# A change to a kernel

A Trainium2 kernel in raw Bass. Each change is traced through the code before it is run; then its result is given, and at the end why.

## The inputs

The reference program's inputs, by name, type and shape:

~~~text
L0_attn_x: float32 [8, 1024, 256]
L0_attn_Mq: float32 [256, 512]
L0_attn_Mk: float32 [256, 512]
L0_attn_Mv: float32 [256, 256]
L0_ffn_w_gate: float32 [704, 256]
L0_ffn_w_up: float32 [704, 256]
L0_ffn_w_down: float32 [256, 704]
L1_attn_w_qkv: float32 [256, 768]
L1_attn_b_qkv: float32 [768]
L1_attn_g_q: float32 [16]
L1_attn_be_q: float32 [16]
L1_attn_g_k: float32 [16]
L1_attn_be_k: float32 [16]
L1_attn_w_proj: float32 [256, 256]
L1_attn_b_proj: float32 [256]
L1_ffn_W: float32 [256, 256]
L1_ffn_b: float32 [256]
L1_ffn_R: float32 [8, 256]
L1_ffn_A: float32 [8, 16, 256]
L1_ffn_B: float32 [8, 256, 16]
~~~

## The kernel

This version passes the check below. Parts that the changes do not touch are left out, as marked.

~~~python
from collections import namedtuple
from contextlib import ExitStack
import numpy as np
import concourse.bass as bass
from concourse import mybir
F32 = mybir.dt.float32
F16 = mybir.dt.float16
I32 = mybir.dt.int32
U32 = mybir.dt.uint32
ALU = mybir.AluOpType
ACT = mybir.ActivationFunctionType
AXX = mybir.AxisListType.X
NB = 8
NT = 8
D = 256
FI = 704
FH = FI // 2
EPS = 1e-5
# ... lines 19 to 23 left out
Use = namedtuple("Use", "bank n mid")
def weave(*lanes):
    at = [[next(g), k, g] for k, g in enumerate(lanes)]
# ... lines 27 to 33 left out
def build(nc, a, out):
    with ExitStack() as ctx:
        def sb(name, shape, dt=F32):
            return ctx.enter_context(nc.sbuf_tensor(name, shape, dt))
        def sem(name):
            return ctx.enter_context(nc.semaphore(name))
# ... lines 40 to 50 left out
        bproj = sb("bproj", [128, 256])
        bmoe = sb("bmoe", [128, 256])
# ... lines 53 to 57 left out
        flag = sb("flag", [1, 1], I32)
        x = [sb(f"x{i}", [128, NT, D]) for i in range(2)]
        def region(name, size):
            big = sb(name, [128, size], mybir.dt.uint8)
            def view(at, shape, dt=F32):
                n = int(np.prod(shape)) * (4 if dt == F32 else 2)
                assert at + n <= size
                v = big[:, at:at + n].bitcast(dt)
# ... lines 66 to 69 left out
        K = 1024
        ua = region("ua", 56 * K)
        qa = ua(0, [8, 512], F16)
        qb = ua(8 * K, [8, 512], F16)
# ... lines 74 to 80 stand in the diff
        th = [ua(6144 + 2816 * i, [FI]) for i in range(2)]
        hq = [ua(11776 + 2816 * i, [FI]) for i in range(3)]
        hT = ua(20 * K, [12, 128], F16).rearrange("p (l k) c -> p l k c", l=2)
# ... lines 84 to 89 stand in the diff
        kop = ub(36 * K, [4, 1024], F16)
        tqn = [[ub(at * K + 4 * K * i, [1024]) for i in range(3)] for at in (0, 20)]
        hilo = [ub((12 + 4 * i) * K, [2048], F16).rearrange("p (w l g n) -> p w l g n", w=2, l=2, g=2) for i in range(2)]
        x2 = ub(20 * K, [NT, D])
        ght = ub(0, [2, 1024], F16)
        tqw = [ub(2816 * i, [FI]) for i in range(8)]
        raw = {"mq": ub(24 * K, [2, 512]), "mk": ub(28 * K, [2, 512]), "mv": ub(32 * K, [2, 256])}
        xhb = sb("xhb", [128, NT, D])
# ... lines 98 to 102 left out
        vaug = sb("vaug", [128, NT, 16, 17])
# ... lines 104 to 107 left out
        rz = sb("rz", [128, 8])
        LN = "0FHM"
# ... lines 110 to 116 left out
        small = sb("small", [128, 512])
        nm16 = sb("nm16", [32, 2, 128], F16)
        idx = sb("idx", [128, NT, 8], U32)
        pS = ctx.enter_context(nc.psum_tensor("pS", [128, 2048], F32))
# ... lines 121 to 126 left out
        r_free = [sem(f"r_free{k}") for k in range(3)]
        s0_in, max0_in, e0_in, rz_in, vs_in, pv0_in = (sem(n) for n in ("s0", "max0", "e0", "rz", "vs", "pv0"))
        o0_in, o0T_in, x1_in = (sem(n) for n in ("o0", "o0T", "x1"))
        fill0 = [sem(f"fill0_{i}") for i in range(2)]
        s1_in, e1_in, pv1_in, o1_in, o1T_in, rc_in, at_in = (sem(n) for n in ("s1", "e1", "pv1", "o1", "o1T", "rc", "at"))
# ... lines 132 to 136 left out
        xh_in = {s: sem(f"xh{s}") for s in LN}
        qx_in, qh_in, hz_in = sem("qx"), sem("qh"), sem("hz")
        sq_in, hn_in, aff_in, hi1_in, lo1_in = (sem(n) for n in ("sq", "hn", "aff", "hi1", "lo1"))
        spill = [sem(f"spill{i}") for i in range(2)]
        lg_in, gate_in, ex_in, gh_in, xb1_in, xb2_in = (sem(n) for n in ("lg", "gate", "ex", "gh", "xb1", "xb2"))
# ... lines 142 to 148 left out
        ring = {}
# ... lines 150 to 176 left out
                    weave(*lanes(i))
        def head_at(hg, h):
            return 64 * (h % 2), 2 * (hg % 2) + h // 2
        def within(b):
# ... lines 181 to 186 stand in the diff
        @block.tensor
        def _(e):
            reg = e.alloc_register("flag_pe")
            used, count, mids = 0, [0, 0, 0], [0, 0, 0]
            def take(key, two=True):
# ... lines 192 to 196 left out
                u = ring[key] = Use(k, count[k], mids[k])
                if u.n > 1:
                    e.wait_ge(r_free[k], u.n - 1)
                return u
            def freed(key):
                u = ring[key]
                e.wait_ge(r_free[u.bank], u.n)
# ... lines 204 to 226 left out
            def ln0(b):
                for tp in range(4):
                    yield 16.4 + tp
                    e.wait_ge(xh_in["0"], 8 * b + 2 * tp + 2)
# ... lines 231 to 236 left out
                for tp in range(4):
                    yield 21.45 + 6 * tp
                    u = take(("v0", b, tp), two=False)
# ... lines 240 to 248 left out
            def projections(b):
                for pair in range(1, 4):
                    for n, (w, jp) in enumerate(((0, 0), (0, 2), (1, 0), (1, 2))):
# ... lines 252 to 258 stand in the diff
                        if n % 16 == 0:
                            pair = n // 16
                            e.wait_ge(fill0[pair % 2], 384 * b + 192 * (pair // 2) + 192)
                        if n > 1:
                            e.wait_ge(e0_in, 64 * b + n - 1)
                        elif b > 1:
                            e.wait_ge(e1_in, 256 * (b - 1))
                        elif b == 1:
                            e.wait_ge(e0_in, 64)
                        o = 128 * (g % 4)
                        for w_, qq in ((0, qa), (1, qb)):
                            for jh in range(2):
                                at = 1024 * (n % 2) + 512 * jh
                                i = e.matmul(pS[:, at:at + 512], ka[:, c, o:o + 128],
# ... lines 273 to 283 stand in the diff
                for k in range(2):
                    i = transpose(pV[:, 256 + 128 * k:384 + 128 * k], oTa[:, 128 * k:128 * k + 128])
                i.then_inc(o0T_in, 1)
            def values0(b, n):
                g, c = n // 8, n % 8
                if c == 0 and (b or g):
                    if g or b < 2:
                        e.wait_ge(x1_in, 8 * b + g)
                    else:
                        e.wait_ge(at_in, 8 * (b - 1))
                e.wait_ge(vs_in, 64 * b + n + 1)
                for jg in range(2):
# ... lines 296 to 302 stand in the diff
                for hf in range(2):
                    yield 9.4 + 4 * hf
                    e.wait_ge(qx_in, 20 * b + 10 * hf + 10)
                    for tp in (2 * hf, 2 * hf + 1):
                        to_T(("T", "F", b), tp, xhf)
            def ffn(b):
# ... lines 309 to 316 left out
                for t in range(NT + 1):
                    s = 10 + 6 * t
                    if t < NT:
# ... lines 320 to 403 left out
            def values1(b, n):
# ... lines 405 to 413 left out
                for hl in range(4):
                    e.wait_ge(e1_in, 256 * b + 4 * n + hl + 1)
# ... lines 416 to 418 left out
            def moe(b):
# ... lines 420 to 434 left out
                for tp in range(5):
                    if tp < 4:
                        yield 8.5 + tp
                        e.wait_ge(xh_in["M"], 8 * b + 2 * tp + 2)
# ... lines 439 to 466 left out
            def heads(b):
                for tp in range(4):
                    yield 25.4 + tp // 2 * .5
                    e.wait_ge(xh_in["H"], 8 * b + 2 * tp + 2)
                    to_T(("T", "H", b), tp, xhb)
            def heads_qkv(b):
                for t in range(NT):
                    yield 26.4 + 7 * (t // 2) + t % 2
                    freed(("T", "H", b, t // 2))
                    for key, at, n in (("qk", 0, 512), ("v", 512, 256)):
                        u = take((key, b, t), two=False)
                        for k in range(2):
                            i = mm3(bank(u)[:, 0:n], columns_of(xT1, k, t), parts(wqkv, k, slice(at, at + n)),
                                    start=(k == 0), stop=(k == 1))
# ... lines 481 to 487 stand in the diff
                        ar = bank(u).rearrange("p (g t c) -> p g t c", g=2, t=2)
                        for t in range(2):
                            for g in range(2):
                                o = 512 * t + 256 * w_ + 128 * g
                                i = transpose(ar[:, g, t, :], tqn[tp % 2][0][:, o:o + 128])
                        i.then_inc(r_full[u.bank], 1)
            def prep():
                for n, (_, _, rn, cols, _) in enumerate(jobs):
                    yield 4 * n + 4.4
                    e.wait_ge(wq_in, 10 * n + 10)
                    for c0 in range(0, cols, 128):
                        w = min(128, cols - c0)
                        u = take(("w", n, c0))
                        i = transpose(bank(u)[0:w, 0:rn], tqw[4 * (n % 2) + 1][0:rn, c0:c0 + w])
                        i.then_inc(r_full[u.bank], 1)
                yield 61.4
                for o in range(2):
                    e.wait_ge(wrow[o], 16 * 8)
                    for k in range(2):
                        u = take(("W", o, k))
                        transpose(bank(u)[:, 0:128], tqw[4 * o][:, k * 128:k * 128 + 128]).then_inc(r_full[u.bank], 1)
                yield 62.4
                e.wait_ge(raw1_in, 16 * 46)
                for k in range(2):
                    u = take(("A", k))
                    transpose(bank(u)[:, 0:128], small[:, k * 128:k * 128 + 128])
                    transpose(bank(u)[:, 128:136], small[0:8, 256 + k * 128:384 + k * 128]).then_inc(r_full[u.bank], 1)
                yield 63.4
                e.wait_ge(wrow[0], 16 * (8 + 16))
                for o in range(2):
                    u = take(("B", o))
                    transpose(bank(u)[:, 0:128], tqw[0][:, 256 * o:256 * o + 128]).then_inc(r_full[u.bank], 1)
# ... lines 520 to 528 left out
        def _(e):
# ... lines 530 to 543 left out
            def ln0(b):
# ... lines 545 to 552 left out
                for tp in range(4):
                    yield 21.55 + 6 * tp
                    u = full(("v0", b, tp))
                    e.activation(vv[:, 2 * tp:2 * tp + 2, :], bank(u).rearrange("p (t n) -> p t n", t=2), ACT.Copy,
                                 scale=1 / WS).then_inc(r_free[u.bank], 1)
# ... lines 558 to 562 left out
                    for n, (w, jp) in enumerate(((0, 0), (0, 2), (1, 0), (1, 2))):
                        yield 16 * (pair - 1) + (1, 2, 4, 5)[n] + .4
                        project(b, pair, w, jp)
            def attn0(b):
# ... lines 567 to 575 stand in the diff
                    yield 9.5 + 4 * hf
                    for tp in (2 * hf, 2 * hf + 1):
                        to_T(("T", "F", b), tp, xT1)
            def ffn(b):
                def gate(t, hv):
                    u = full(("gu", b, t, hv, 0))
                    if t:
                        v = ring["gu", b, t - 1, hv, 1]
                        e.wait_ge(r_free[v.bank], v.n)
                    e.activation(th[hv][:, 0:FH], bank(u)[:, 0:FH], ACT.Tanh, scale=0.5 / WS).then_inc(r_mid[u.bank], 1)
                for t in range(NT + 1):
                    s = 10 + 6 * t
                    if t < NT:
# ... lines 589 to 600 left out
            def general(b, hg):
# ... lines 602 to 604 left out
                with e.If_cmp(reg, 0, "IS_NE"):
                    e.wait_ge(gT, k + 1)
                    e.copy(nm16[:, 0, :], pS[0:32, 0:128]).then_inc(ghi, 1)
                with e.Else():
                    e.sem_inc(ghi, 1)
            def attn1(b):
                for n in range(64):
# ... lines 612 to 617 left out
                    for hl in range(4):
                        e.wait_ge(s1_in, 256 * b + 4 * n + hl + 1)
                        e.activation(EB[(4 * n + hl) % 8], pS[:, 512 * hl:512 * hl + 512], ACT.Exp).then_inc(e1_in, 1)
            def moe(b):
                for tp in range(4):
                    yield tp + .5
                    to_T(("T", "A", b), tp, xT1, AS)
                hb = oTb.rearrange("p (t n) -> p t n", t=8)
                for tp in range(5):
                    if tp < 4:
                        yield 8.5 + tp
                        to_T(("T", "M", b), tp, xT1)
                    if tp:
                        yield 8.7 + tp
                        for t in (2 * tp - 2, 2 * tp - 1):
                            u = ring["rt", b, t]
                            e.wait_ge(r_mid[u.bank], u.mid)
                            e.activation(hb[:, t, :], bank(u)[:, 8:136], ACT.Copy, scale=1 / WS).then_inc(r_free[u.bank], 1)
                yield 14.6
                e.wait_ge(gate_in, gate_at(b, 1))
                ex = small[:, 128:192]
                e.activation(ex, ex, ACT.Exp).then_inc(ex_in, 1)
                for hf in range(2):
                    yield 19.5 + hf
                    high(("ghT", b, hf), ght[:, 0, 512 * hf:512 * hf + 512], 1.0, lambda v: v)
            def heads(b):
                for tp in range(4):
                    yield 25.5 + tp // 2 * .5
                    to_T(("T", "H", b), tp, xT1)
            def heads_norm(b):
                for tp in range(4):
                    yield 27.6 + 7 * tp
                    qk, sq, _ = tqn[tp % 2]
                    u = ring["qk", b, 2 * tp + 1]
                    e.wait_ge(r_free[u.bank], u.n)
# ... lines 653 to 659 stand in the diff
                    for w_ in range(2):
                        n = 8 * b + 2 * tp + w_
                        u = full(("qkT", b, tp, w_))
                        f = fq[:, 512 * w_:512 * w_ + 512]
                        if tp > 1:
                            e.wait_ge(lo1_in, n - 3)
                        e.activation(f, bank(u), ACT.Identity, scale=gb[:, 2 * w_:2 * w_ + 1],
                                     bias=gb[:, 2 * w_ + 1:2 * w_ + 2]).then_inc(r_free[u.bank], 1)
                        if tp > 1 and w_ == 0:
                            e.wait_ge(spill[tp % 2], 128 * b + 64)
                        e.wait_ge(r_free[u.bank], u.n)
                        e.copy(hl[:, w_, 0, :, :], f.rearrange("p (g c) -> p g c", g=2)).then_inc(hi1_in, 1)
            def prep():
                for n, (_, _, rn, cols, _) in enumerate(jobs):
                    yield 4 * n + 4.5
                    for c0 in range(0, cols, 128):
                        w = min(128, cols - c0)
                        high(("w", n, c0), job_to(n, c0 // 128, w)[:, 0, :], WS, lambda v: v[0:w, 0:rn])
                yield 61.5
                for o in range(2):
                    for k in range(2):
                        high(("W", o, k), wmoe[:, 0, k, 128 * o:128 * o + 128], WS, lambda v: v[:, 0:128])
                yield 62.5
                for k in range(2):
                    u = full(("A", k))
                    e.activation(wmoe[:, 0, k, 264:392], bank(u)[:, 0:128], ACT.Copy, scale=WS)
                    e.activation(wmoe[:, 0, k, 256:264], bank(u)[:, 128:136], ACT.Copy, scale=WS).then_inc(r_mid[u.bank], 1)
                yield 63.5
                for o in range(2):
                    high(("B", o), bt[:, 0, o * 128:(o + 1) * 128], WS, lambda v: v[:, 0:128])
                e.wait_ge(raw1_in, 16 * 46)
                e.activation(wproj[:, 0, :, :], raw["proj"], ACT.Copy, scale=WS).then_inc(w_hi, 1)
                e.wait_ge(wq_in, 145)
                e.activation(wqkv[:, 0, :, :], raw["qkv"], ACT.Copy, scale=WS).then_inc(w_hi, 1)
# ... lines 694 to 702 left out
        def _(e):
# ... lines 704 to 708 left out
            def low(key, dst, hi, scale, view):
                u = ring[key]
                e.wait_ge(r_mid[u.bank], u.mid)
                e.scalar_tensor_tensor(dst, view(bank(u)), scale, hi, ALU.mult, ALU.subtract).then_inc(r_free[u.bank], 1)
# ... lines 713 to 718 left out
            def add_to(key, dst, scale):
                u = full(key)
                e.scalar_tensor_tensor(dst, bank(u)[:, 0:256], scale, dst, ALU.mult, ALU.add).then_inc(r_free[u.bank], 1)
# ... lines 722 to 728 left out
            def quant(done, n0, src, dst, n, tmp, rn=128):
# ... lines 730 to 733 left out
                e.tensor_reduce(am[0:rn, 0:nb], blk(src), AXX, ALU.max, apply_absolute_value=True).then_inc(done, 1)
                yield
                e.wait_ge(done, n0 + 1)
                e.tensor_scalar(sc[0:rn, 0:nb], am[0:rn, 0:nb], 1.0 / 6.0, 1e-12, ALU.mult, ALU.max).then_inc(done, 1)
# ... lines 738 to 742 left out
                e.tensor_scalar(rs[0:rn, 0:nb], rs[0:rn, 0:nb], NUDGE, None, ALU.mult).then_inc(done, 1)
                yield
                e.wait_ge(done, n0 + 4)
                e.tensor_tensor(blk(t0), blk(src), wide(rs), ALU.mult).then_inc(done, 1)
                yield
                e.wait_ge(done, n0 + 5)
                e.tensor_scalar(t1.bitcast(I32), t0.bitcast(I32), EXPMASK, None, ALU.bitwise_and).then_inc(done, 1)
                yield
                e.wait_ge(done, n0 + 6)
                e.tensor_scalar(t1, t1, 1.0, MAGIC, ALU.max, ALU.mult).then_inc(done, 1)
                yield
                e.wait_ge(done, n0 + 7)
                e.tensor_tensor(t2, t0, t1, ALU.add).then_inc(done, 1)
                yield
                e.wait_ge(done, n0 + 8)
                e.tensor_tensor(t0, t2, t1, ALU.subtract).then_inc(done, 1)
                yield
                e.wait_ge(done, n0 + 9)
                e.tensor_tensor(blk(dst), blk(t0), wide(sc), ALU.mult).then_inc(done, 1)
# ... lines 762 to 765 left out
            def ln0(b):
                xb = x[b % 2]
                if b == 0:
# ... lines 769 to 772 left out
                    for n, (dst, scale) in enumerate(((mv, WS), (mq, WS / 8), (mk, WS))):
                        e.wait_ge(w_hi, n + 1)
                        e.scalar_tensor_tensor(dst[:, 1, :, :], raw[("mv", "mq", "mk")[n]], scale, dst[:, 0, :, :],
                                               ALU.mult, ALU.subtract).then_inc(m_in, 1)
                for hf in range(2):
# ... lines 778 to 780 left out
                    for t in range(4 * hf, 4 * hf + 4):
                        statistics("0", b, t, xb[:, t, :])
                for hf in range(2):
                    yield 14.5 + hf
                    for t in range(4 * hf, 4 * hf + 4):
                        normalise("0", b, t, xh0[:, t, :], xb[:, t, :])
# ... lines 787 to 795 left out
                        yield 16 * (pair - 1) + (1, 2, 4, 5)[n] + .4
                        project(b, pair, w, jp)
            def attn0(b):
# ... lines 799 to 828 stand in the diff
                        e.tensor_copy(oTa[:, :], pV[:, 0:256]).then_inc(o0_in, 1)
            def ffn_in(b):
                xb = x[b % 2]
                for hf in range(2):
                    yield .5 + hf
                    for t in range(4 * hf, 4 * hf + 4):
                        e.wait_ge(x1_in, 8 * b + t + 1)
                        statistics("F", b, t, xb[:, t, :])
                yield 4.5
                for t in range(NT):
                    normalise("F", b, t, xhf[:, t, :], xb[:, t, :])
                for hf in range(2):
                    xf = xhf[:, 4 * hf:4 * hf + 4, :].rearrange("p t d -> p (t d)")
                    steps = quant(qx_in, 20 * b + 10 * hf, xf, xf, 1024, tqa)
                    for n, some in enumerate((3, 3, 2, 2)):
                        yield 5.5 + 4.1 * hf + .9 * n
                        if n == 0:
                            e.wait_ge(xh_in["F"], 8 * b + 4 * hf + 4)
# ... lines 847 to 850 left out
            def ffn(b):
                def gate_up(t, hv):
                    g, u = ring["gu", b, t, hv, 0], ring["gu", b, t, hv, 1]
                    e.wait_ge(r_mid[g.bank], g.mid)
                    e.scalar_tensor_tensor(th[hv][:, FH:2 * FH], th[hv][:, 0:FH], 1.0, bank(g)[:, 0:FH],
                                           ALU.add, ALU.mult).then_inc(r_free[g.bank], 1)
# ... lines 857 to 859 left out
                    e.wait_ge(r_free[g.bank], g.n)
                    e.scalar_tensor_tensor(h_[t % 2][:, FH * hv:FH * hv + FH], th[hv][:, FH:2 * FH], 0.5 / WS ** 2,
                                           bank(u)[:, 0:FH], ALU.mult, ALU.mult).then_inc(r_free[u.bank], 1)
                steps = None
                for t in range(NT + 1):
# ... lines 865 to 873 left out
                    if t < NT:
# ... lines 875 to 878 left out
                        for hv in range(2):
                            u = ring["gu", b, t, hv, 1]
                            e.wait_ge(r_free[u.bank], u.n)
# ... lines 882 to 930 left out
            def moe(b):
                for tp in range(4):
                    yield tp + .5
                    to_T(("T", "A", b), tp, xT1, AS)
            def moe_x3(b):
                for tp in range(4):
# ... lines 937 to 942 left out
                    for t in (2 * tp, 2 * tp + 1):
                        u = ring["proj", b, t]
                        e.wait_ge(r_free[u.bank], u.n)
# ... lines 946 to 950 left out
            def moe_gate(b):
                lg, l8, ex, e8, gt, w2 = (part(n) for n in range(6))
                s8, d8, r8 = small[:, 384:392], small[:, 392:400], small[:, 400:408]
                for tp in range(5):
# ... lines 955 to 957 left out
                    if tp:
                        yield 8.65 + tp
                        for t in (2 * tp - 2, 2 * tp - 1):
                            u = full(("rt", b, t))
                            e.tensor_scalar(lg[:, t, :], bank(u)[:, 0:8], 1 / WS, None, ALU.mult).then_inc(r_mid[u.bank], 1)
# ... lines 963 to 967 left out
                e.tensor_tensor(ex, lg, l8[:, :, 0:1].to_broadcast([128, 8, 8]), ALU.subtract).then_inc(gate_in, 1)
                yield 15.5
                e.wait_ge(ex_in, b + 1)
                e.tensor_reduce(s8, ex, AXX, ALU.add).then_inc(gate_in, 1)
# ... lines 972 to 980 left out
                e.tensor_tensor(w2, it, idx[:, :, 0:1].to_broadcast([128, 8, 8]), ALU.is_equal).then_inc(gate_in, 1)
                e.tensor_tensor(gt, it, idx[:, :, 1:2].to_broadcast([128, 8, 8]), ALU.is_equal).then_inc(gate_in, 1)
                e.wait_ge(gate_in, done + 20)
                e.tensor_tensor(gt, gt, w2, ALU.add).then_inc(gate_in, 1)
                e.wait_ge(gate_in, done + 21)
                e.tensor_tensor(gt, gt, ex, ALU.mult).then_inc(gate_in, 1)
                e.wait_ge(gate_in, done + 22)
                e.tensor_reduce(d8, gt, AXX, ALU.add).then_inc(gate_in, 1)
                e.wait_ge(gate_in, done + 23)
                e.scalar_tensor_tensor(d8, s8, 1e-6, d8, ALU.mult, ALU.add).then_inc(gate_in, 1)
# ... lines 991 to 993 left out
                e.tensor_tensor(gt, gt, r8.unsqueeze(2).to_broadcast([128, 8, 8]), ALU.mult).then_inc(gate_in, 1)
                yield 18.5
                hg_ = oTb.rearrange("p (g r) -> p g r", r=16)
                for t in range(5, NT):
                    u = ring["rt", b, t]
                    e.wait_ge(r_free[u.bank], u.n)
                e.wait_ge(gate_in, done + 26)
                e.tensor_tensor(hg_, hg_, small[:, 256:320].unsqueeze(2).to_broadcast([128, 64, 16]), ALU.mult).then_inc(gh_in, 1)
                for hf in range(2):
                    yield 19.5 + hf
                    at = slice(512 * hf, 512 * hf + 512)
                    low(("ghT", b, hf), ght[:, 1, at], ght[:, 0, at], 1.0, lambda v: v)
# ... lines 1006 to 1013 stand in the diff
                for hf in range(2):
                    yield 12.5 + hf
                    for t in range(4 * hf, 4 * hf + 4):
                        u = ring["dn", b, t]
                        e.wait_ge(r_free[u.bank], u.n)
                        statistics("H", b, t, xb[:, t, :])
                for hf in range(2):
                    yield 20.6 + hf
                    for t in range(4 * hf, 4 * hf + 4):
                        normalise("H", b, t, xhb[:, t, :], xb[:, t, :])
                for tp in range(4):
                    yield 25.6 + tp // 2 * .5
                    to_T(("T", "H", b), tp, xT1)
            def heads_bias(b):
                for t in range(NT):
# ... lines 1029 to 1036 left out
                    u = full(("qk", b, t))
                    at = slice(512 * (t % 2), 512 * (t % 2) + 512)
                    e.scalar_tensor_tensor(tqn[tp % 2][0][:, at], bank(u), 1 / WS, bqkv[:, 0:512], ALU.mult, ALU.add).then_inc(r_free[u.bank], 1)
                    u = full(("v", b, t))
                    e.scalar_tensor_tensor(vaug[:, t, :, 0:16], bank(u)[:, 0:256].rearrange("p (h d) -> p h d", d=16), 1 / WS,
                                           bqkv[:, 512:768].rearrange("p (h d) -> p h d", d=16), ALU.mult, ALU.add).then_inc(r_free[u.bank], 1)
            def heads_norm(b):
# ... lines 1044 to 1074 stand in the diff
                    steps = quant(wq_in, 10 * n, row[0:rn, 0:cols], to[0:rn, 0:cols], cols,
                                  (t0[0:rn, 0:cols], t1[0:rn, 0:cols], row[0:rn, 0:cols]), rn=rn)
                    yield 4 * n + .5
                    e.wait_ge(wrow[n % 2], 16 * (n // 2 + 1))
                    run(steps, 3)
                    yield 4 * n + 1.5
                    run(steps, 3)
                    yield 4 * n + 2.5
                    run(steps, 3)
                    yield 4 * n + 3.5
                    if n > 1:
                        full(("w", n - 2, 128 * ((cols_of(n - 2) - 1) // 128)))
                    run(steps, 1)
            def prep_low():
# ... lines 1089 to 1097 left out
                for o in range(2):
                    for k in range(2):
                        at = slice(128 * o, 128 * o + 128)
# ... lines 1101 to 1108 left out
                for o in range(2):
                    at = slice(128 * o, 128 * o + 128)
# ... lines 1111 to 1114 left out
                e.tensor_reduce(small[:, 256:320].rearrange("p (k g) -> p k g", k=2), wv, AXX, ALU.add).then_inc(wq_in, 1)
                e.tensor_reduce(small[:, 320:352], bv, AXX, ALU.add).then_inc(wq_in, 1)
                e.wait_ge(wq_in, 142)
                e.tensor_scalar(small[:, 256:352], small[:, 256:352], -1.0 / 16, None, ALU.mult).then_inc(wq_in, 1)
                e.wait_ge(wq_in, 143)
                e.tensor_tensor(wv, wv, small[:, 256:320].rearrange("p (k g) -> p k g", k=2).unsqueeze(3).to_broadcast([128, 2, 32, 16]),
                                ALU.add).then_inc(wq_in, 1)
                e.tensor_tensor(bv, bv, small[:, 320:352].unsqueeze(2).to_broadcast([128, 32, 16]), ALU.add).then_inc(wq_in, 1)
                e.wait_ge(w_hi, 4)
                e.scalar_tensor_tensor(wproj[:, 1, :, :], raw["proj"], WS, wproj[:, 0, :, :], ALU.mult, ALU.subtract).then_inc(w_in, 1)
                e.wait_ge(w_hi, 5)
                e.scalar_tensor_tensor(wqkv[:, 1, :, :], raw["qkv"], WS, wqkv[:, 0, :, :], ALU.mult, ALU.subtract).then_inc(w_in, 1)
                e.tensor_scalar(gb[:, 0:2], gb[:, 0:2], 0.25, None, ALU.mult).then_inc(w_in, 1)
                p4, w1 = small[0:1, 0:64], small[0:1, 64:128]
                e.wait_ge(gbrow, 64)
                for n, (c, d_) in enumerate(((0, 2), (0, 3), (1, 2), (1, 3))):
                    e.tensor_tensor(w1[:, 16 * n:16 * n + 16], p4[:, 16 * c:16 * c + 16], p4[:, 16 * d_:16 * d_ + 16], ALU.mult).then_inc(w_in, 1)
                e.wait_ge(w_in, 7)
                e.tensor_reduce(fl[0:1, 8:9], w1[:, 0:16], AXX, ALU.max, apply_absolute_value=True).then_inc(w_in, 1)
                e.tensor_reduce(fl[0:1, 9:10], w1[:, 48:64], AXX, ALU.add, apply_absolute_value=True).then_inc(w_in, 1)
                e.tensor_tensor(w1[:, 16:48], w1[:, 16:48], w1[:, 16:48], ALU.mult).then_inc(w_in, 1)
                e.wait_ge(w_in, 10)
                e.tensor_reduce(fl[0:1, 10:12], w1[:, 16:48].rearrange("p (a b) -> p a b", a=2), AXX, ALU.add).then_inc(w_in, 1)
                e.wait_ge(half_in, 1)
                e.tensor_reduce(fl[0:1, 12:13], fl[0:1, 10:12], AXX, ALU.add).then_inc(w_in, 1)
                e.wait_ge(w_in, 12)
                e.scalar_tensor_tensor(fl[0:1, 13:14], fl[0:1, 8:9], 4.0, fl[0:1, 12:13], ALU.mult, ALU.add).then_inc(w_in, 1)
                e.wait_ge(w_in, 13)
                e.scalar_tensor_tensor(fl[0:1, 14:15], fl[0:1, 13:14], 4.0, fl[0:1, 9:10], ALU.mult, ALU.add).then_inc(w_in, 1)
# ... lines 1144 to 1159 left out
        def _(e):
# ... lines 1161 to 1166 left out
            for n in range(8):
                e.memset(iota[:, n:n + 1], float(n)).then_inc(const_in, 1)
            e.memset(vaug[:, :, :, 16:17], 1.0).then_inc(const_in, 1)
            e.memset(wd[:, :, 5, :], 0.0).then_inc(const_in, 1)
            def spread(s, b, at):
                yield at
                e.wait_ge(stat_in[s], 16 * b + 16)
# ... lines 1174 to 1193 stand in the diff
                e.tensor_tensor(fl[0:1, 10:12], fl[0:1, 10:12], halfp[0:1, 0:2], ALU.pow).then_inc(half_in, 1)
            def lanes_x(i):
# ... lines 1196 to 1203 stand in the diff
        def _(e):
            reg = e.alloc_register("flag_sp")
            def load_x(b):
                e.dma_start(x[b % 2][:, :, :], tiles_of(a["L0_attn_x"][b])).then_inc(x_in[b % 2], 16)
# ... lines 1208 to 1214 left out
            e.dma_start(bproj[:, :], rows(a["L1_attn_b_proj"])).then_inc(raw1_in, 16)
            e.dma_start(bmoe[:, :], rows(a["L1_ffn_b"])).then_inc(raw1_in, 16)
# ... lines 1217 to 1219 left out
            for n in range(8):
                e.dma_start(small[16 * n:16 * n + 16, 0:256], a["L1_ffn_A"][n]).then_inc(raw1_in, 16)
            e.dma_start(small[0:8, 256:512], a["L1_ffn_R"]).then_inc(raw1_in, 16)
            def fill(b, pair, w):
                for jp in (0, 2):
                    u = ring["qk0", b, pair, w, jp]
                    e.wait_ge(r_free[u.bank], u.n)
# ... lines 1227 to 1245 left out
            def moe_in(b):
# ... lines 1247 to 1249 left out
                e.dma_start(x2, tiles_of(between[b % 2])).then_inc(back_in, 16)
            def moe_out(b):
                yield 25.7
                u = ring["base", b, 7]
                e.wait_ge(r_free[u.bank], u.n)
# ... lines 1255 to 1261 stand in the diff
                if b + 2 < NB:
                    yield 26.8
                    e.wait_ge(stored[b % 2], 16 * (b // 2 + 1))
                    load_x(b + 2)
            def heads(b):
                if b:
# ... lines 1268 to 1274 stand in the diff
                    e.wait_ge(lo1_in, 8 * b + 2 * tp + 2)
                    for w_ in range(2):
# ... lines 1277 to 1283 stand in the diff
                            at = 64 * par + 16 * s_
                            e.dma_start(kop[at:at + 16, :, 256 * tp:256 * tp + 256],
                                        scr[b % 2, 1, s_ % 2, 0:128, 256 * tp:256 * tp + 256].rearrange(
                                            "(h p d) n -> p d h n", p=2, d=16)[par]).then_inc(keys_in, 16)
                yield 60
                if b == 0:
                    e.wait_ge(const_in, 14)
                for hg in range(2):
                    queries(b, hg)
            def queries(b, hg):
                o = 2 * (hg % 2)
                for par in range(2):
                    if hg < 2:
                        for c in range(2):
                            at = 64 * par + 48 + c
                            e.dma_start(qop[at:at + 1, o:o + 2, :].rearrange("a h (c n) -> a (h c) n", n=128),
                                        wd[64:80, 0, 5, 0:128]).then_inc(fill1[hg % 2], 16)
                    for s_ in range(3):
                        at = 64 * par + 16 * s_
# ... lines 1303 to 1307 left out
            def general(b, hg):
# ... lines 1309 to 1311 left out
                with e.If_cmp(reg, 0, "IS_NE"):
                    e.wait_ge(glo, k + 1)
                    for par in range(2):
                        for c in range(2):
                            at = 64 * par + 48 + c
# ... lines 1317 to 1328 left out
            def prep():
                for n, (src, n0, rn, cols, _) in enumerate(jobs):
                    yield 4 * n - 4
                    if n > 1:
                        e.wait_ge(wq_in, 10 * (n - 1))
                    e.dma_start(tqw[4 * (n % 2)][0:rn, 0:cols], src[n0:n0 + rn, :]).then_inc(wrow[n % 2], 16)
                yield 57
                for n in range(2):
                    e.wait_ge(wq_in, 130 + 10 * n)
                    e.dma_start(tqw[4 * n][:, 0:256], a["L1_ffn_W"][128 * n:128 * n + 128, :]).then_inc(wrow[n], 16)
                yield 62
                u = ring["W", 0, 1]
                e.wait_ge(r_full[u.bank], u.n)
                for o in range(2):
                    for n in range(8):
                        e.dma_start(tqw[0][:, 256 * o + 16 * n:256 * o + 16 * n + 16], a["L1_ffn_B"][n, o * 128:(o + 1) * 128, :]).then_inc(wrow[0], 16)
                yield 63.6
                u = ring["A", 1]
                e.wait_ge(r_full[u.bank], u.n)
                for c, name in enumerate(("g_q", "be_q", "g_k", "be_k")):
                    e.dma_start(small[0:1, 16 * c:16 * c + 16], a["L1_attn_" + name].rearrange("(a n) -> a n", a=1)).then_inc(gbrow, 16)
# ... lines 1350 to 1378 left out
~~~

## The check

Each version is built for the chip and then run in the instruction-level simulator with its race detector on. The run must end, and the outputs must be finite and agree with the reference within bounds. A version can fail by a data race, a semaphore race, a deadlock, NaN or inf, wrong values, a read of memory that it has not written, or a refusal by the build. The simulator fills memory that was never written with NaN and refuses most reads of bytes that still belong to an earlier tile.

## Change 1, to the kernel above

~~~diff
--- before.py
+++ after.py
@@ -74,7 +74,6 @@
         ka = ua(16 * K, [8, 512], F16)
         vs = [ua(at * K, [8, 32]) for at in (24, 25, 54, 55)]
         sh = ua(26 * K, [16, 256], F16).rearrange("p (w l j) n -> p w l j n", w=2, l=2)
-        EA = [ua((34 + 4 * i) * K, [1024]) for i in range(3)]
         vv = ua(46 * K, [8, 256])
         xh0 = ua(46 * K, [8, 256])
         h_ = [ua(3072 * i, [768]) for i in range(2)]
@@ -84,6 +83,7 @@
         xhf = ua(26 * K, [8, 256])
         tqa = [ua((34 + 4 * i) * K, [1024]) for i in range(3)]
         ub = region("ub", 52 * K)
+        EA = [*(ua((34 + 4 * i) * K, [1024]) for i in range(3)), ub(44 * K, [1024])]
         EB = [ub(2 * K * i, [512]) for i in range(8)]
         oTb = ub(16 * K, [1024])
         qop = ub(20 * K, [4, 1024], F16)
@@ -181,6 +181,9 @@
             return 0 <= b < NB
         def fill1_at(b, hg):
             return 16 * (22 * b + 10 + 12 * (hg // 2))
+        def norm(tp, n):
+            at = 256 * (tp % 2) + 64 * (n + 1)
+            return small[:, at:at + 64]
         def gate_at(b, n):
             return 26 * b + n
         block = ctx.enter_context(nc.Block())
@@ -252,7 +255,7 @@
                         yield 16 * (pair - 1) + (1, 2, 4, 5)[n] + .3
                         project(b, pair, w, jp)
             def attn0(b):
-                for n in range(66):
+                for n in range(67):
                     yield n
                     if n < 64:
                         g, c = n // 8, n % 8
@@ -273,11 +276,11 @@
                                              qq[:, 4 * jh:4 * jh + 4, o:o + 128], start=(w_ == 0), stop=(w_ == 1))
                         i.then_inc(s0_in, 1)
                     yield n + .2
-                    if n > 2 and (n - 3) % 8 == 7:
-                        outputs0(b, (n - 3) // 8)
+                    if n > 3 and (n - 4) % 8 == 7:
+                        outputs0(b, (n - 4) // 8)
                     yield n + .8
-                    if n > 1:
-                        values0(b, n - 2)
+                    if n > 2:
+                        values0(b, n - 3)
                 outputs0(b, 7)
             def outputs0(b, g):
                 e.wait_ge(o0_in, 8 * b + g + 1)
@@ -296,7 +299,7 @@
                     for jl in range(4):
                         j = 4 * jg + jl
                         i = e.matmul(pV[32 * jl:32 * jl + 32, 128 * jg:128 * jg + 128], vs[n % 4][:, j, :],
-                                     EA[n % 3][:, 128 * j:128 * j + 128], start=(c == 0 and jg == 0), stop=(c == 7),
+                                     EA[n % 4][:, 128 * j:128 * j + 128], start=(c == 0 and jg == 0), stop=(c == 7),
                                      skip_group_check=True)
                 i.then_inc(pv0_in, 1)
             def ffn_in(b):
@@ -481,7 +484,7 @@
                         i.then_inc(r_full[u.bank], 1)
             def heads_T(b):
                 for tp in range(4):
-                    yield 32.45 + 7 * tp
+                    yield 33.45 + 7 * tp
                     e.wait_ge(hn_in, 52 * b + 13 * tp + 13)
                     for w_ in range(2):
                         u = take(("qkT", b, tp, w_), two=False)
@@ -567,9 +570,9 @@
                 for n in range(64):
                     yield n
                     e.wait_ge(max0_in, 64 * b + n + 1)
-                    if n > 2:
-                        e.wait_ge(pv0_in, 64 * b + n - 2)
-                    e.activation(EA[n % 3], pS[:, 1024 * (n % 2):1024 * (n % 2) + 1024], ACT.Exp,
+                    if n > 3:
+                        e.wait_ge(pv0_in, 64 * b + n - 3)
+                    e.activation(EA[n % 4], pS[:, 1024 * (n % 2):1024 * (n % 2) + 1024], ACT.Exp,
                                  bias=nmaxa[:, n % 32:n % 32 + 1], accum_out=zz[:, n % 8:n % 8 + 1]).then_inc(e0_in, 1)
             def ffn_in(b):
                 for hf in range(2):
@@ -653,7 +656,7 @@
                     e.activation(sq, qk, ACT.Square).then_inc(sq_in, 1)
             def heads_T(b):
                 for tp in range(4):
-                    yield 32.5 + 7 * tp
+                    yield 33.5 + 7 * tp
                     fq, hl = tqn[tp % 2][2], hilo[tp % 2]
                     if b == 0 and tp == 0:
                         e.wait_ge(fin, 1)
@@ -799,30 +802,23 @@
                 def outputs(g):
                     e.wait_ge(o0T_in, 8 * b + g + 1)
                     e.tensor_tensor(x[b % 2][:, g, :], x[b % 2][:, g, :], pV[:, 256:512], ALU.add).then_inc(x1_in, 1)
-                for n in range(67):
+                for n in range(68):
                     yield n
                     if n < 64:
                         e.wait_ge(s0_in, 64 * b + n + 1)
                         e.tensor_reduce(nmaxa[:, n % 32:n % 32 + 1], pS[:, 1024 * (n % 2):1024 * (n % 2) + 1024], AXX, ALU.max,
                                         negate=True).then_inc(max0_in, 1)
-                    if n > 2 and (n - 3) % 8 == 7:
-                        outputs((n - 3) // 8)
-                    yield n + .2
+                    if n > 3 and (n - 4) % 8 == 7:
+                        outputs((n - 4) // 8)
+                    yield n + .75
                     if 0 < n < 65:
                         m = n - 1
                         c = m % 8
                         e.wait_ge(e0_in, 64 * b + m + 1)
                         e.reciprocal(rz[:, c:c + 1], zz[:, c:c + 1]).then_inc(rz_in, 1)
-                        if m > 3:
-                            e.wait_ge(pv0_in, 64 * b + m - 3)
-                        if m == 0:
-                            u = ring["v0", b, 3]
-                            e.wait_ge(r_free[u.bank], u.n)
-                        e.wait_ge(rz_in, 64 * b + m + 1)
-                        e.tensor_scalar(vs[m % 4], vv[:, :, 32 * c:32 * c + 32], rz[:, c:c + 1], None, ALU.mult).then_inc(vs_in, 1)
                     yield n + .9
-                    if n > 1 and (n - 2) % 8 == 7:
-                        g = (n - 2) // 8
+                    if n > 2 and (n - 3) % 8 == 7:
+                        g = (n - 3) // 8
                         e.wait_ge(pv0_in, 64 * b + 8 * g + 8)
                         if g:
                             e.wait_ge(o0T_in, 8 * b + g)
@@ -1006,8 +1002,7 @@
                 for t in range(NT):
                     if t % 2 == 0:
                         yield 21.6 + t // 2
-                    if t == 0:
-                        e.wait_ge(xb2_in, b + 1)
+                    e.wait_ge(xb2_in, 8 * b + t + 1)
                     add_to(("base", b, t), x2[:, t, :], 1 / WS)
             def heads(b):
                 xb = x[b % 2]
@@ -1044,31 +1039,8 @@
                 for tp in range(4):
                     yield 28.6 + 7 * tp
                     qk, sq, _ = tqn[tp % 2]
-                    v, y, w = (small[:, 64 * n:64 * n + 64] for n in range(4 * (tp % 2) + 1, 4 * (tp % 2) + 4))
-                    n = 52 * b + 13 * tp
                     e.wait_ge(sq_in, 4 * b + tp + 1)
-                    e.tensor_reduce(v, sq.rearrange("p (g d) -> p g d", d=16), AXX, ALU.add).then_inc(hn_in, 1)
-                    e.wait_ge(hn_in, n + 1)
-                    e.tensor_scalar(v, v, 1.0 / 16, EPS, ALU.mult, ALU.add).then_inc(hn_in, 1)
-                    e.wait_ge(hn_in, n + 2)
-                    e.tensor_scalar(y.bitcast(I32), v.bitcast(I32), -0.5, float(0x5F3759DF), ALU.mult, ALU.add).then_inc(hn_in, 1)
-                    for r in range(3):
-                        yield 29.6 + 7 * tp + r
-                        e.wait_ge(hn_in, n + 3 + 3 * r)
-                        e.tensor_tensor(w, y, y, ALU.mult).then_inc(hn_in, 1)
-                        e.wait_ge(hn_in, n + 4 + 3 * r)
-                        e.scalar_tensor_tensor(w, w, -0.5, v, ALU.mult, ALU.mult).then_inc(hn_in, 1)
-                        e.wait_ge(hn_in, n + 5 + 3 * r)
-                        e.scalar_tensor_tensor(y, w, 1.5, y, ALU.add, ALU.mult).then_inc(hn_in, 1)
-                    qg = qk.rearrange("p (g d) -> p g d", d=16)
-                    e.wait_ge(hn_in, n + 12)
-                    e.tensor_tensor(qg, qg, y.unsqueeze(2).to_broadcast([128, 64, 16]), ALU.mult).then_inc(hn_in, 1)
-                    yield 33.2 + 7 * tp
-                    hl = hilo[tp % 2]
-                    for w_ in range(2):
-                        e.wait_ge(hi1_in, 8 * b + 2 * tp + w_ + 1)
-                        f = tqn[tp % 2][2][:, 512 * w_:512 * w_ + 512].rearrange("p (g c) -> p g c", g=2)
-                        e.tensor_tensor(hl[:, w_, 1, :, :], f, hl[:, w_, 0, :, :], ALU.subtract).then_inc(lo1_in, 1)
+                    e.tensor_reduce(norm(tp, 0), sq.rearrange("p (g d) -> p g d", d=16), AXX, ALU.add).then_inc(hn_in, 1)
             def prep():
                 for n, (_, _, rn, cols, _) in enumerate(jobs):
                     row, to, t0, t1 = (tqw[4 * (n % 2) + i] for i in range(4))
@@ -1174,20 +1146,61 @@
                 e.tensor_scalar(var[s][:, :], ag[s][:, :, 1], EPS, None, ALU.add).then_inc(rstd_in[s], 1)
                 e.wait_ge(rstd_in[s], 2 * b + 1)
                 e.tensor_tensor(rstd[s][:, :], var[s][:, :], half[:, 0:1].to_broadcast([128, NT]), ALU.pow).then_inc(rstd_in[s], 1)
+            def attn0(b):
+                for m in range(64):
+                    yield m + 1.8
+                    c = m % 8
+                    if m > 3:
+                        e.wait_ge(pv0_in, 64 * b + m - 3)
+                    if m == 0:
+                        u = ring["v0", b, 3]
+                        e.wait_ge(r_free[u.bank], u.n)
+                    e.wait_ge(rz_in, 64 * b + m + 1)
+                    e.tensor_scalar(vs[m % 4], vv[:, :, 32 * c:32 * c + 32], rz[:, c:c + 1], None, ALU.mult).then_inc(vs_in, 1)
             def ffn(b):
                 yield 0
                 e.wait_ge(s0_in, 64 * b + 64)
                 for h in h_:
                     e.memset(h[:, FI:768], 0.0).then_inc(hz_in, 1)
             def heads(b):
-                yield 22
-                e.wait_ge(xh_in["H"], 8 * b + 8)
-                xb = x[b % 2][:, :, :]
-                e.tensor_tensor(xb, xb, bproj[:, :].unsqueeze(1).to_broadcast([128, 8, 256]), ALU.add).then_inc(xb1_in, 1)
+                for t in range(NT):
+                    yield 22.5 + t
+                    e.wait_ge(xh_in["H"], 8 * b + t + 1)
+                    xb = x[b % 2][:, t, :]
+                    e.tensor_tensor(xb, xb, bproj[:, :], ALU.add).then_inc(xb1_in, 1)
+            def heads_norm(b):
+                for tp in range(4):
+                    qk = tqn[tp % 2][0]
+                    v, y, w = (norm(tp, i) for i in range(3))
+                    n = 52 * b + 13 * tp
+                    yield 29 + 7 * tp
+                    e.wait_ge(hn_in, n + 1)
+                    e.tensor_scalar(v, v, 1.0 / 16, EPS, ALU.mult, ALU.add).then_inc(hn_in, 1)
+                    e.wait_ge(hn_in, n + 2)
+                    e.tensor_scalar(y.bitcast(I32), v.bitcast(I32), -0.5, float(0x5F3759DF), ALU.mult, ALU.add).then_inc(hn_in, 1)
+                    for r in range(3):
+                        yield 29.9 + 7 * tp + r
+                        e.wait_ge(hn_in, n + 3 + 3 * r)
+                        e.tensor_tensor(w, y, y, ALU.mult).then_inc(hn_in, 1)
+                        e.wait_ge(hn_in, n + 4 + 3 * r)
+                        e.scalar_tensor_tensor(w, w, -0.5, v, ALU.mult, ALU.mult).then_inc(hn_in, 1)
+                        e.wait_ge(hn_in, n + 5 + 3 * r)
+                        e.scalar_tensor_tensor(y, w, 1.5, y, ALU.add, ALU.mult).then_inc(hn_in, 1)
+                    yield 32.1 + 7 * tp
+                    qg = qk.rearrange("p (g d) -> p g d", d=16)
+                    e.wait_ge(hn_in, n + 12)
+                    e.tensor_tensor(qg, qg, y.unsqueeze(2).to_broadcast([128, 64, 16]), ALU.mult).then_inc(hn_in, 1)
+                    hl = hilo[tp % 2]
+                    for w_ in range(2):
+                        yield 34.1 + 7 * tp + w_ * .8
+                        e.wait_ge(hi1_in, 8 * b + 2 * tp + w_ + 1)
+                        f = tqn[tp % 2][2][:, 512 * w_:512 * w_ + 512].rearrange("p (g c) -> p g c", g=2)
+                        e.tensor_tensor(hl[:, w_, 1, :, :], f, hl[:, w_, 0, :, :], ALU.subtract).then_inc(lo1_in, 1)
             def moe(b):
-                yield 9
-                e.wait_ge(xh_in["M"], 8 * b + 8)
-                e.tensor_tensor(x2, x2, bmoe[:, :].unsqueeze(1).to_broadcast([128, 8, 256]), ALU.add).then_inc(xb2_in, 1)
+                for t in range(NT):
+                    yield 8.5 + t
+                    e.wait_ge(xh_in["M"], 8 * b + t + 1)
+                    e.tensor_tensor(x2[:, t, :], x2[:, t, :], bmoe[:, :], ALU.add).then_inc(xb2_in, 1)
             def prep():
                 yield 64
                 e.wait_ge(w_in, 11)
@@ -1196,8 +1209,8 @@
                 return [*([ffn(i), spread("F", i, 1.6)] if within(i) else []),
                         *([spread("0", i + 1, 3.6)] if within(i + 1) else [])]
             def lanes_y(i):
-                return [*([prep()] if i < 0 else []), *([spread("M", i - 1, 6), moe(i - 1)] if within(i - 1) else []),
-                        *([spread("H", i, 14), heads(i)] if within(i) else [])]
+                return [*([attn0(i + 1)] if within(i + 1) else []), *([prep()] if i < 0 else []), *([spread("M", i - 1, 6), moe(i - 1)] if within(i - 1) else []),
+                        *([spread("H", i, 14), heads(i), heads_norm(i)] if within(i) else [])]
             e.wait_ge(raw1_in, 16 * 46)
             phases(lanes_x, lanes_y)
         @block.sync
@@ -1255,7 +1268,7 @@
                 e.dma_start(tiles_of(out[b]), x2).then_inc(out_in, 16)
             def heads_store(b):
                 yield 22.6
-                e.wait_ge(xb1_in, b + 1)
+                e.wait_ge(xb1_in, 8 * b + 8)
                 if b > 1:
                     e.wait_ge(back_in, 16 * (b - 1))
                 e.dma_start(tiles_of(between[b % 2]), x[b % 2][:, :, :]).then_inc(stored[b % 2], 16)
@@ -1268,7 +1281,7 @@
                     yield 30
                     e.wait_ge(s1_in, 256 * b)
                 for tp in range(4):
-                    yield 33.8 + 7 * tp
+                    yield 35 + 7 * tp
                     hl = hilo[tp % 2]
                     if b == 0 and tp == 0:
                         e.wait_ge(ones_in, 2)
@@ -1277,7 +1290,7 @@
                         for l in range(2):
                             e.dma_start(scr[b % 2, w_, l, :, 256 * tp:256 * tp + 256].rearrange("(g p) n -> p g n", p=128),
                                         hl[:, w_, l, :, :]).then_inc(spill[tp % 2], 16)
-                    yield 36 + 7 * tp
+                    yield 36.9 + 7 * tp
                     e.wait_ge(spill[tp % 2], 128 * b + 64 * (tp // 2 + 1))
                     for par in range(2):
                         for s_ in range(3):
~~~

### Trace

1. The hunks in order.
 - `EA` goes from three slots to four; the new slot is `ub(44 * K, [1024])`.
 - `norm(tp, n)` names slices of `small`.
 - PE `attn0`: 67 trips, values three behind, outputs four behind; `EA[n % 4]`.
 - PE and ACT `heads_T` move one key later.
 - ACT exp waits `pv0_in` at 64b+n-3.
 - DVE `attn0`: 68 trips; the reciprocal moves from key n+.2 to n+.75; the `vs` scaling leaves.
 - DVE `base` waits `xb2_in` per tile.
 - DVE `heads_norm` keeps only the reduce.
 - Pool gains `attn0`, `heads_norm`, and per-tile `heads` and `moe`.
 - SP waits `xb1_in` 8b+8 and moves its spill keys.

2. Space for `EA[3]`. It takes bytes 45056 to 49152 of `ub`, whose size is 53248, so the assert holds. Among printed views `kop` ends at 36K + 8K = 44K, `raw["mv"]` at 34K, `tqn` at 32K. None overlaps. The places of `raw["proj"]` and `raw["qkv"]` are on left-out lines.

3. Slot reuse of `EA`. Exp n=4 writes slot 0 and waits `pv0_in` 1, so values 0 have been read. Exp 63 writes slot 3 and waits 60, so values 59 are done. For n=0 to 3 of a later batch, exp waits `max0_in`, which follows `s0_in` from PE. PE issued and completes that matmul after values 63 of the previous batch; the Trainium skill's TensorE page says matmuls complete in program order. Slots are safe.

4. PE and DVE indices in `attn0`. Values 7 run at n=10, key 10.8. The DVE copy runs at n=10, key 10.9, after `pv0_in` 8. PE `outputs0(0)` is at 11.2 and DVE `outputs(0)` at 11.0, waiting `o0T_in` 1. PE values 8 at 11.8 wait `x1_in` 1. At the end, values 63 are at n=66, the copy at 66.9, `outputs0(b, 7)` follows PE's loop, and `outputs(7)` is DVE n=67. Counts agree.

5. `rz` crosses engines now: can reciprocal m overwrite `rz[:, m % 8]` while Pool still reads m-8? The reciprocal waits exp m, which waited `pv0_in` m-3, and values m-4 waited `vs_in` m-3. Pool has therefore finished m-4. `vs[m % 4]` is held by Pool's own `pv0_in` 64b+m-3. `vv` shares bytes with `xh0`, which DVE writes later; DVE's final `o0T_in` wait follows all `vs_in`. These three close.

6. `hn_in` is incremented by DVE (1) and Pool (12) per tp. Could DVE's reduce for tp=1 fill one of Pool's waits for tp=0? That reduce waits `sq_in` 2, given by ACT's Square at key 34.6. On ACT, `heads_T` tp=0 at 33.5 precedes it and waits for transposes that PE issues after `hn_in` 13. For tp=2 the keys are 41.6 and 40.5. The order holds, provided the two ACT generators share a weave, as their common key scale shows.

7. Removed DVE waits: `hi1_in` used to order DVE after PE's reads of `qk`. The reduce of tp=1 at 35.6 now waits a Square behind ACT's `full(("qkT", ...))` of tp=0, so DVE writes for t=4 remain ordered. `norm` gives columns 64 to 255 and 320 to 511, as the old slices did. `moe` uses of `small` end on DVE at `hg_`, before DVE's reduce lets Pool in. The low half on Pool follows `hi1_in`; ACT's rewrite of `f` still waits `lo1_in` n-3, and SP waits 8b+2tp+2.

8. `xb1_in` and `xb2_in` now rise by 8 per batch. Tile t waits `xh_in` 8b+t+1, and the consumers wait 8b+t+1 and 8b+8. SP at key 22.6 now waits for Pool's key 29.5. Pool's path there needs ACT 27.6 and DVE 28.6, and no printed line on that path waits for an SP item issued after 22.6. The counts fit.

9. Operands on Pool: all are in SBUF; no PSUM operand is moved. `scalar_tensor_tensor` on this engine is new; the Trainium skill does not say whether it is refused.

10. Pool's program order in the first phase. `lanes_y(-1)` weaves `attn0(0)` with `prep()`. Pool's `prep` yields 64, so `vs` for m=62 (key 62 + 1.8 = 63.8) is issued before it and m=63 (64.8) after. At m=62 Pool waits `rz_in` 63, which DVE gives at n=63, key 63.75. Formerly that reciprocal was at 63.2, and Pool's `prep` had no `attn0` in front of it.

11. What does DVE do near 63.75? `prep_low` raises `w_in` to 11 and then runs `e.wait_ge(half_in, 1)`. Only Pool's `prep` gives `half_in`. From the `small[:, 256:320]` reduce to that wait no yield is printed, so the wait belongs to one segment. The segment reads ACT's products of key 63.5 (`w_hi` 4 and 5) and needs `gbrow`, issued by SP at 63.6. Its own yield is on a left-out line; the printed .4, .5, .6 pattern for PE, ACT and DVE puts it just after 63.5, and Pool's 64 is placed to follow it.

12. With that key below 63.75, DVE stops at `half_in` 1 before the reciprocal of m=62. Pool stops at `rz_in` 63 before `prep`, which would give `half_in`. DVE waits for Pool and Pool for DVE, and PE cannot run values 62. Before the change, DVE had done this reciprocal at 63.2 and Pool's `prep` waited only on `w_in` 11. A key between 63.75 and 64 or later would avoid the cycle, since Pool would then reach 64.

13. Weighing. The memory reuse and the counts checked close on named waits. The remaining doubts are the `raw` places, Pool's `scalar_tensor_tensor`, and the cycle of step 12, which is met on every schedule if the hidden key follows the printed pattern. The forecast is a deadlock in the first phase between DVE at `half_in` and Pool at `rz_in`, with real doubt left by the unseen yield.

Verdict before the run: it deadlocks (chance of passing: 42 in 100).

### Result

The version was refused by the build.

~~~text
ValueError: I-50353: Engine Pool is invalid for TensorScalarPtr instruction. Must be DVE. A scalar_tensor_tensor runs only on the Vector engine (DVE), and the compiler refuses the program. Use nc.vector.scalar_tensor_tensor
  line 1215, in _: phases(lanes_x, lanes_y)
  line 177, in phases: weave(*lanes(i))
  line 29, in weave: place = next(first[2], None)
  line 1186, in heads_norm: e.scalar_tensor_tensor(w, w, -0.5, v, ALU.mult, ALU.mult).then_inc(hn_in, 1)
~~~

## Trying a fix

The build refuses `e.scalar_tensor_tensor(w, w, -0.5, v, ALU.mult, ALU.mult)`, line 1186 of Pool's `heads_norm`: the instruction runs only on DVE. The change moved the Newton rounds to Pool, and the following `scalar_tensor_tensor(y, w, 1.5, y, ...)` has the same slip. One round needs `tensor_tensor` and `tensor_scalar` only: y*y, w*v, w*-0.5+1.5, w*y. That is four links instead of three, while PE waits for 13 `hn_in` per tp, and left-out lines may rely on that count. A separate semaphore for the added link keeps it. Steps 10 to 12 also name a likely cycle: DVE at `half_in` 1 before the reciprocal at 63.75, Pool at `rz_in` 63 before `prep` at 64. Moving Pool's `prep` to 63.7 puts it ahead of that wait at 63.8.

~~~diff
--- before.py
+++ after.py
@@ -138,4 +138,5 @@
         qx_in, qh_in, hz_in = sem("qx"), sem("qh"), sem("hz")
         sq_in, hn_in, aff_in, hi1_in, lo1_in = (sem(n) for n in ("sq", "hn", "aff", "hi1", "lo1"))
+        newton_in = sem("newton")
         spill = [sem(f"spill{i}") for i in range(2)]
         lg_in, gate_in, ex_in, gh_in, xb1_in, xb2_in = (sem(n) for n in ("lg", "gate", "ex", "gh", "xb1", "xb2"))
@@ -1184,7 +1185,9 @@
                         e.tensor_tensor(w, y, y, ALU.mult).then_inc(hn_in, 1)
                         e.wait_ge(hn_in, n + 4 + 3 * r)
-                        e.scalar_tensor_tensor(w, w, -0.5, v, ALU.mult, ALU.mult).then_inc(hn_in, 1)
+                        e.tensor_tensor(w, w, v, ALU.mult).then_inc(newton_in, 1)
+                        e.wait_ge(newton_in, 12 * b + 3 * tp + r + 1)
+                        e.tensor_scalar(w, w, -0.5, 1.5, ALU.mult, ALU.add).then_inc(hn_in, 1)
                         e.wait_ge(hn_in, n + 5 + 3 * r)
-                        e.scalar_tensor_tensor(y, w, 1.5, y, ALU.add, ALU.mult).then_inc(hn_in, 1)
+                        e.tensor_tensor(y, w, y, ALU.mult).then_inc(hn_in, 1)
                     yield 32.1 + 7 * tp
                     qg = qk.rearrange("p (g d) -> p g d", d=16)
@@ -1203,5 +1206,5 @@
                     e.tensor_tensor(x2[:, t, :], x2[:, t, :], bmoe[:, :], ALU.add).then_inc(xb2_in, 1)
             def prep():
-                yield 64
+                yield 63.7
                 e.wait_ge(w_in, 11)
                 e.tensor_tensor(fl[0:1, 10:12], fl[0:1, 10:12], halfp[0:1, 0:2], ALU.pow).then_inc(half_in, 1)
~~~

Both refused instructions are gone, each link still waits for the one before, and `hn_in` still rises by 13 per tp. `newton_in` rises by 3 per tp and 12 per batch. At 63.7 Pool owes DVE nothing that the segment up to `half_in` needs, wherever its hidden key lies near 63.6 or 64. Risks left are the unseen places of `raw["proj"]` and `raw["qkv"]` against `EA[3]`, the integer `tensor_scalar` on Pool, and hidden waits. Passing is somewhat likelier than not. Chance of passing: 57 in 100.

The patched version passed the check.

The run confirms that Pool's new instruction forms build and that `newton_in` orders them; the patched version was not run on a chip. The patch cures the fault and keeps the norm on Pool, giving up none of the change: a round has one more instruction and one more wait. The `prep` edit rests on a guess at the left-out yield of `prep_low`, and no run tested it alone, so it is not proven.

## Why change 1 failed

The deciding rule comes from the message: a `scalar_tensor_tensor` is accepted only in the vector engine's block. It holds for the instruction kind, so no count, key or wait around it matters, and the build stops before any wait is simulated.

In the kernel before the change, the same two lines stood in the vector engine's `heads_norm`, which protected them.

On a chip. The build refuses this version, so no program exists and nothing reaches a chip.

The trace in hindsight. Step 9 touched the cause and left it open, as one doubt among several. The printed `scalar_tensor_tensor` lines of the kernel before the change, such as those in `low`, `add_to`, `gate_up`, `moe_gate` and `prep_low`, are in the vector block, and the printed lines of Pool's block had none. That made it a new instruction kind there, to rank first, since a refusal by the build precedes any deadlock.

Step 13 ranked the cycle of step 12 above it, although that cycle rests on the unseen yield of `prep_low`. Whether the failing version had the cycle was not run. The patched version does not have it as step 12 describes it: `yield 63.7` puts Pool's `pow` before the scaling of m=62 at 63.8. The pass fits the suspicion without proving it.

To carry over. When instructions are moved to another engine's block, check each instruction kind for whether that engine accepts it before tracing semaphores; `scalar_tensor_tensor` is accepted only on the vector engine. If it is split into more instructions, recount every wait on the semaphore they increment, or give the added link a semaphore of its own.
